# A change to a kernel

A Trainium2 kernel in raw Bass. Each change is traced through the code before it is run; then its result is given, and at the end why.

## The inputs

From the reference program:

~~~python
kernel_name = 'mk_flamingo_gated_d1_seqx_r2_970b48'
~~~

The reference program's inputs, by name, type and shape:

~~~text
x: float32 [2, 2048, 512]
ctx_1024: float32 [2, 77, 512]
mask_BxSxS2_ik0: int32 [2, 2048, 77]
g_xattn: float32 [1]
g_ffn: float32 [1]
L0_xattn_Wq: float32 [512, 512]
L0_xattn_bq: float32 [512]
L0_xattn_Wk: float32 [512, 512]
L0_xattn_bk: float32 [512]
L0_xattn_Wv: float32 [512, 512]
L0_xattn_bv: float32 [512]
L0_xattn_Wo: float32 [512, 512]
L0_xattn_bo: float32 [512]
L0_ffn_gate_w: float32 [8, 512]
L0_ffn_w1: float32 [8, 512, 2048]
L0_ffn_w2: float32 [8, 2048, 512]
~~~

## The kernel

This version passes the check below. Parts that the changes do not touch are left out, as marked.

~~~python
from contextlib import ExitStack
import numpy as np
import concourse.bass as bass
from concourse import mybir
F32 = mybir.dt.float32
F32R = mybir.dt.float32r
BF16 = mybir.dt.bfloat16
I32 = mybir.dt.int32
U32 = mybir.dt.uint32
ALU = mybir.AluOpType
ACT = mybir.ActivationFunctionType
AX = mybir.AxisListType
P = 128
BANK = 512
EPS = 1e-5
MASKED = -1.0e30
BITS = 30
STEPS = BITS // 2
def wait(eng, sem, value):
    if not isinstance(value, int) or value > 0:
        eng.wait_ge(sem, value)
class Tally:
    def __init__(self, sem):
        self.sem, self.n = sem, 0
    def mark(self, ins):
        ins.then_inc(self.sem, 1)
        self.n += 1
        return self.n
def flamingo_layer(nc, x, ctx_in, mask, g_xattn, g_ffn, Wq, bq, Wk, bk, Wv, bv, Wo, bo, gate_w, w1, w2, out):
    B, S, D = x.shape
    J = ctx_in.shape[1]
    E, _, F = w1.shape
    CAP = 2 * S // E
    KD = D // P
    KF = F // P
    TB = S // P
    NT = B * TB
    Q = 4
    NQ = NT // Q
    QB = NQ // B
    NC = CAP // P
    G = B * E
    BJ = B * J
    JE = J + E
    NV = 5
    SCALE = float(D) ** -0.5
# ... lines 47 to 50 left out
    xn_rows = nc.dram_tensor("xn_rows", [B * S, D], F32, kind="Internal").ap()
# ... lines 52 to 56 left out
    with whole:
        def sem(name):
            return whole.enter_context(nc.semaphore(name))
        def keep(name, shape, dt):
            return whole.enter_context(nc.sbuf_tensor(name, shape, dt))
        bank = [whole.enter_context(nc.psum_tensor(f"bank{i}", [P, BANK], F32)) for i in range(8)]
        ident = keep("ident", [P, P], F32)
# ... lines 64 to 67 left out
        values = keep("values", [P, B, TB, E, NV], BF16)
        gates = keep("gates", [P, 2], F32)
        logits = keep("logits", [P, B, TB, E], F32)
        chooser = ExitStack()
        def choice(name, dt, shape=(P, TB, E)):
            return chooser.enter_context(nc.sbuf_tensor(name, list(shape), dt))
# ... lines 74 to 93 left out
        def first(name, shape, dt):
            return early.enter_context(nc.sbuf_tensor(name, shape, dt))
        with early:
# ... lines 97 to 142 left out
            iota_i = first("iota_i", [P, P], I32)
        w1h = keep("w1h", [P, KF, KD, P], F32R)
        w1l = keep("w1l", [P, KF, KD, P], F32R)
        w2h = keep("w2h", [P, KF, D], F32R)
        w2l = keep("w2l", [P, KF, D], F32R)
        raw1 = keep("raw1", [P, 2, KD, P], F32)
        raw2 = keep("raw2", [P, 2, D], F32)
        xTh = keep("xTh", [P, B, KD, CAP], F32R)
        xTl = keep("xTl", [P, B, KD, CAP], F32R)
        hf = keep("hf", [P, 2, CAP], F32)
        hh = keep("hh", [P, 2, CAP], F32R)
        hl = keep("hl", [P, 2, CAP], F32R)
        xg = keep("xg", [P, 2, D], F32)
        onehot = keep("onehot", [P, TB, P], BF16)
        blockhot = keep("blockhot", [P, TB, NC], BF16)
        carried = keep("carried", [P, TB, NC, NV], BF16)
        got = keep("got", [P, NC, NV], F32)
        slot_gate = keep("slot_gate", [P, B, 2, NC], F32)
        slot_row = keep("slot_row", [P, B, NC], U32)
        consts = sem("consts")
        pool_start = sem("pool_start")
        lin = [sem(f"lin{i}") for i in range(7)]
        prep_full = sem("prep_full")
        prep_act = sem("prep_act")
        prep_dve = sem("prep_dve")
# ... lines 168 to 194 left out
        pexped = sem("pexped")
        bit_count = sem("bit_count")
        bit_total = sem("bit_total")
        pick_in = sem("pick_in")
        pick_sum = sem("pick_sum")
        chosen_all = sem("chosen_all")
        iotas = sem("iotas")
        w1_in = [sem(f"w1_in{i}") for i in range(2)]
        w2_in = [sem(f"w2_in{i}") for i in range(2)]
        w1_high = sem("w1_high")
        w2_high = sem("w2_high")
        w1_low = sem("w1_low")
        w2_low = sem("w2_low")
        hot = sem("hot")
        slots_sum = sem("slots_sum")
        slots_got = sem("slots_got")
        slots_own = sem("slots_own")
        slots_ready = sem("slots_ready")
        gathered = [sem(f"gathered{i}") for i in range(2)]
        gathers = sem("gathers")
        scatters = sem("scatters")
        x_turned = sem("x_turned")
        x_high = sem("x_high")
        x_split = sem("x_split")
        h_sum = sem("h_sum")
        h_act = sem("h_act")
        h_high = sem("h_high")
        h_split = sem("h_split")
        y_sum = sem("y_sum")
        y_act = sem("y_act")
        y_dve = sem("y_dve")
# ... lines 226 to 238 left out
        BC = 3 * KD
        needs_in = {"cols": (0, 5 * 16), "ctx": (1, 16), "turn_k": (2, 16), "qk": (3, 16), "turn_v": (4, 16),
                    "turn_o": (5, 16)}
        def wait_evacuated(eng, n):
            eng.wait_ge(prep_act, n // 2 + 1)
            if n >= 1:
                eng.wait_ge(prep_dve, (n + 1) // 2)
        def prep_pe(pe):
            pe.wait_ge(consts, 1)
            for n, (name, i, after) in enumerate(steps):
                bk = bank[n % 2]
                if name in needs_in:
                    which, value = needs_in[name]
                    pe.wait_ge(lin[which], value)
                if n >= 2:
                    pe.wait_ge(prep_act if n % 2 == 0 else prep_dve, n // 2)
                if after is not None:
                    wait_evacuated(pe, after)
# ... lines 257 to 306 left out
        def prep_out(eng, mine, is_act):
            def copy(dst, src, scale=None, bias=None):
                if is_act:
                    if bias is not None:
                        return eng.activation(dst, src, ACT.Identity, bias=bias)
                    return eng.activation(dst, src, ACT.Copy, scale=1.0 if scale is None else scale)
                if bias is not None:
                    return eng.tensor_scalar(dst, src, bias, None, ALU.add)
                if scale is not None:
                    return eng.tensor_scalar(dst, src, scale, None, ALU.mult)
                return eng.tensor_copy(dst, src)
# ... lines 318 to 372 left out
        T_BANKS = (2, 3, 4)
        O_BANKS = (bank[0], bank[1])
        SC_BANK, VG_BANK, CHOICE_BANK = bank[5], bank[6], bank[7]
        CHOOSE_FROM, PLACES = QB + 1, 4
        def turn_bank(turn):
            return bank[T_BANKS[turn_at[turn] % 3]]
        def pe_bank_free(pe, turn):
            wait(pe, turn_out, turn_at[turn] - 2)
        def attention_pe(pe, between):
            for it in range(NQ + 1):
# ... lines 383 to 420 left out
                for i in range(Q):
                    q = it - 1
                    if q >= 0:
                        b = q // QB
                        if i == 0:
                            if q == 0:
                                wait_evacuated(pe, len(steps) - 1)
                            pe.wait_ge(turn_out, turn_at["e", q, 0] + 1)
                            wait(pe, logit_out, q)
                        n = Q * q + i
                        wait(pe, added, n - 1)
                        pe.matmul(O_BANKS[n % 2][:, :], eT[:, q % 2, i * P:(i + 1) * P], vo[:, b, :],
                                  start=True, stop=True).then_inc(weighed, 1)
                        last = pe.matmul(VG_BANK[:, i * E:(i + 1) * E], eT[:, q % 2, i * P:(i + 1) * P], vg[:, b, :],
                                         start=True, stop=True)
# ... lines 436 to 438 left out
                    if i == 0 and q < NQ:
                        pe.wait_ge(turn_out, turn_at["s", q, 0] + 1)
                        wait(pe, sc_ready, q)
                        for t in range(Q):
                            last = pe.transpose(SC_BANK[:, t * JE:(t + 1) * JE], sT[:, q % 2, t * P:(t + 1) * P],
# ... lines 444 to 447 left out
        def attention_act(act):
            def sums(q):
                act.wait_ge(x_in[q % 3], 16 * (q // 3 + 1))
                wait(act, stats1, q)
                for i in range(Q):
                    last = act.activation(spare[:, i, :], x_s[:, q % 3, i, :], ACT.Copy,
                                          accum_out=xsum[:, q % 2, i:i + 1])
                last.then_inc(x_summed, 1)
                act.wait_ge(x_summed, q + 1)
                act.activation(xmean[:, q % 2, :], xsum[:, q % 2, :], ACT.Copy, scale=-1.0 / D).then_inc(mean_ready, 1)
            def squares(q):
                act.wait_ge(mean_ready, q + 1)
                wait(act, normed1, q - 1)
                for i in range(Q):
                    last = act.activation(spare[:, i, :], x_s[:, q % 3, i, :], ACT.Square,
                                          bias=xmean[:, q % 2, i:i + 1], accum_out=xvar[:, q % 2, i:i + 1])
                last.then_inc(stats1, 1)
            sums(0)
            for it in range(NQ + 1):
                q = it
                if q < NQ:
                    for i in range(Q):
                        act.wait_ge(turned, turn_at["x", q, i] + 1)
                        if q >= 2:
                            act.wait_ge(turned, turn_at["s", q - 2, 0] + 1)
                        act.activation(xT[:, q % 2, :, i * P:(i + 1) * P],
                                       turn_bank(("x", q, i))[:, :].rearrange("p (k t) -> p k t", k=KD), ACT.Copy)\
                           .then_inc(turn_out, 1)
                q = it - 1
                if q >= 0:
                    act.wait_ge(turned, turn_at["e", q, 0] + 1)
                    wait(act, routed, q - 1)
                    act.wait_ge(consts, 3)
                    act.activation(eT[0:J, q % 2, :], turn_bank(("e", q, 0))[0:J, :], ACT.Copy).then_inc(turn_out, 1)
                q = it
                if q < NQ:
                    squares(q)
                    act.wait_ge(turned, turn_at["s", q, 0] + 1)
                    wait(act, scored, q - 1)
                    act.activation(sT[:, q % 2, :], turn_bank(("s", q, 0))[0:JE, :], ACT.Copy).then_inc(turn_out, 1)
                    if q + 1 < NQ:
                        sums(q + 1)
                    act.wait_ge(smax_ready, q + 1)
                    if q >= 2:
                        act.wait_ge(turned, turn_at["e", q - 2, 0] + 1)
                        act.wait_ge(added, Q * (q - 1))
                    for i in range(Q):
                        last = act.activation(ex[:, q % 2, i, :], sc[:, q % 2, i, :], ACT.Exp,
                                              bias=smaxn[:, q % 2, i:i + 1], accum_out=rsum[:, q % 2, i:i + 1])
                    last.then_inc(exped, 1)
                if it == CHOOSE_FROM:
                    choice_act(act, 0)
        def attention_pool(pool):
            own = Tally(pool_own)
            def first_deviations(q):
                s = q % 2
                pool.wait_ge(stats1, q + 1)
                own.mark(pool.tensor_scalar(norm1[:, s, 0, :], xvar[:, s, :], 1.0 / D, EPS, ALU.mult, ALU.add))
                pool.wait_ge(pool_own, own.n)
                pool.tensor_tensor(norm1[:, s, 1, :], norm1[:, s, 0, :], powers[:, :], ALU.pow).then_inc(normed1, 1)
            def second_deviations(q):
                mv, nm, s = mv2, norm2, q % 2
                own.mark(pool.tensor_scalar(nm[:, s, 0, :], mv[:, s, :, 1], EPS, None, ALU.add))
                own.mark(pool.tensor_scalar(nm[:, s, 1, :], mv[:, s, :, 0], -1.0, None, ALU.mult))
                pool.wait_ge(pool_own, own.n)
                pool.tensor_tensor(nm[:, s, 2, :], nm[:, s, 0, :], powers[:, :], ALU.pow).then_inc(deviated2, 1)
                pool.wait_ge(deviated2, q + 1)
                own.mark(pool.tensor_tensor(nm[:, s, 3, :], nm[:, s, 1, :], nm[:, s, 2, :], ALU.mult))
                pool.wait_ge(pool_own, own.n)
            def mask_biases(q):
                if q == 0:
                    pool.wait_ge(mask_in, 16)
                    pool.wait_ge(prep_dve, 5)
                wait(pool, sc_ready, q - 1)
                wait(pool, mask_ready, q)
                own.mark(pool.tensor_scalar(mflag[:, :, :], mask_i[:, Q * q:Q * q + Q, :], 0.0, MASKED,
                                            ALU.is_equal, ALU.mult))
                pool.wait_ge(pool_own, own.n)
                pool.tensor_tensor(mbias[:, q % 2, :, :], mflag[:, :, :],
                                   cb[:, q // QB, :].unsqueeze(1).to_broadcast([P, Q, J]), ALU.add)\
                    .then_inc(mask_ready, 1)
# ... lines 529 to 547 left out
        def attention_dve(dve, own, between):
            def step(ins):
                own.mark(ins)
                dve.wait_ge(dve_own, own.n)
            def logits_out(q):
                s = q % 2
                dve.wait_ge(routed, q + 1)
                step(dve.tensor_tensor(lg1[:, 0, :, :], VG_BANK[:, 0:Q * E].rearrange("p (i e) -> p i e", i=Q),
                                       rinv[:, s, :].unsqueeze(2).to_broadcast([P, Q, E]), ALU.mult))
                step(dve.tensor_tensor(lg1[:, 1, :, :], lg1[:, 0, :, :], xg1[:, s, :, :], ALU.add))
                dve.wait_ge(deviated2, q + 1)
                dve.tensor_tensor(logits[:, q // QB, (q % QB) * Q:(q % QB) * Q + Q, :], lg1[:, 1, :, :],
                                  norm2[:, s, 2, :].unsqueeze(2).to_broadcast([P, Q, E]), ALU.mult)\
                   .then_inc(logit_out, 1)
            def weigh(q, i):
                n = Q * q + i
                if i == 0:
                    dve.wait_ge(exped, q + 1)
                    step(dve.reciprocal(rinv[:, q % 2, :], rsum[:, q % 2, :]))
                    if q >= 2:
                        dve.wait_ge(x1_out[q % 2], 16 * (q // 2))
                        dve.wait_ge(normed2, Q * (q - 1))
                dve.wait_ge(weighed, n + 1)
                dve.scalar_tensor_tensor(out=x1[:, q % 2, i, :], in0=O_BANKS[n % 2][:, :],
                                         scalar=rinv[:, q % 2, i:i + 1], in1=x_s[:, q % 3, i, :],
                                         op0=ALU.mult, op1=ALU.add).then_inc(added, 1)
            for it in range(NQ + 2):
# ... lines 575 to 581 left out
                if q < NQ:
# ... lines 583 to 589 left out
                    for i in range(Q):
                        last = dve.scalar_tensor_tensor(out=sc[:, q % 2, i, :], in0=bk[:, i, 0:J],
                                                        scalar=norm1[:, q % 2, 1, i:i + 1],
                                                        in1=mbias[:, q % 2, i, :], op0=ALU.mult, op1=ALU.add)
                        own.mark(last) if i < Q - 1 else last.then_inc(sc_ready, 1)
                    dve.wait_ge(sc_ready, q + 1)
                    dve.wait_ge(dve_own, own.n)
# ... lines 597 to 604 left out
                if 0 <= q < NQ:
# ... lines 606 to 611 left out
                    for i in range(Q):
                        last = dve.bn_aggr(mv2[:, q % 2, i, :], st2[:, i, :])
                        own.mark(last) if i < Q - 1 else last.then_inc(stats2, 1)
                between(it, 3)
        def rows_stored(eng):
            for i in range(2):
                eng.wait_ge(x1_out[i], 16 * (NQ // 2))
                eng.wait_ge(xn_out[i], 16 * (NQ // 2))
        NE = TB * E
        N_PIECES = STEPS + 3
        def flat(t):
            return t[:, :, :].rearrange("p t e -> p (t e)")
        def over_tiles(t):
            return t.unsqueeze(1).to_broadcast([P, TB, E])
        def tile_counts(dve, dst, flags):
            with nc.allow_low_precision(reason="counts up to 16"):
                return dve.tensor_reduce(dst, flags, AX.X, ALU.add)
        def choice_act(act, b):
            act.wait_ge(pdiff, b + 1)
            act.activation(flat(pexp), flat(prob), ACT.Exp).then_inc(pexped, 1)
        def choice_dve(dve, own, b, piece):
            def step(ins):
                own.mark(ins)
                dve.wait_ge(dve_own, own.n)
            over_e = [pstat[:, i, :].unsqueeze(2).to_broadcast([P, TB, E]) for i in range(3)]
            if piece == 0:
                dve.wait_ge(logit_out, QB * (b + 1))
                lg = logits[:, b, :, :]
                step(dve.tensor_reduce(pstat[:, 0, :], lg, AX.X, ALU.max))
                dve.tensor_tensor(prob[:, :, :], lg, over_e[0], ALU.subtract).then_inc(pdiff, 1)
                own.mark(dve.memset(found[:, 0, 3, :], 0.0))
                dve.wait_ge(pexped, b + 1)
                step(dve.tensor_reduce(pstat[:, 1, :], pexp[:, :, :], AX.X, ALU.add))
                step(dve.reciprocal(pstat[:, 2, :], pstat[:, 1, :]))
                step(dve.tensor_tensor(prob[:, :, :], pexp[:, :, :], over_e[2], ALU.mult))
            if 1 <= piece <= STEPS:
                s = piece - 1
                dve.wait_ge(bit_total, b * STEPS + s + 1)
                step(dve.scalar_tensor_tensor(out=found[:, s % 2, 0:3, :],
                                              in0=CHOICE_BANK[:, 0:3 * E].rearrange("p (c e) -> p c e", c=3),
                                              scalar=float(CAP), in1=cand[:, :, :].bitcast(F32),
                                              op0=ALU.is_ge, op1=ALU.mult))
                step(dve.tensor_reduce(found[:, 1 - s % 2, 3, :], found[:, s % 2, :, :].rearrange("p c e -> p e c"),
                                       AX.X, ALU.max))
            thr = found[:, STEPS % 2, 3, :]
            if piece < STEPS:
                s = piece
                step(dve.tensor_tensor(cand[:, :, :], bit_table[:, s, :, :],
                                       found[:, s % 2, 3, :].bitcast(I32).unsqueeze(1).to_broadcast([P, 3, E]),
                                       ALU.bitwise_or))
                step(dve.tensor_tensor(atleast[:, :, :, :], prob[:, :, :].unsqueeze(1).to_broadcast([P, 3, TB, E]),
                                       cand[:, :, :].bitcast(F32).unsqueeze(2).to_broadcast([P, 3, TB, E]),
                                       ALU.is_ge))
                tile_counts(dve, count[:, :, :], atleast[:, :, :, :].rearrange("p c t e -> p c e t"))\
                    .then_inc(bit_count, 1)
            elif piece == STEPS:
                step(dve.tensor_tensor(above[:, :, :], prob[:, :, :], over_tiles(thr), ALU.is_gt))
                step(dve.tensor_tensor(tied[:, :, :], prob[:, :, :], over_tiles(thr), ALU.is_equal))
                tile_counts(dve, count[:, 0, :], above[:, :, :].rearrange("p t e -> p e t")).then_inc(pick_in, 1)
                vals = values[:, b, :, :, :]
                step(dve.tensor_scalar(prob[:, :, :], prob[:, :, :], gates[:, 1:2], None, ALU.mult))
                step(dve.tensor_copy(vals[:, :, :, 2], prob[:, :, :]))
                step(dve.tensor_tensor(pexp[:, :, :], prob[:, :, :], vals[:, :, :, 2], ALU.subtract))
                step(dve.tensor_copy(vals[:, :, :, 3], pexp[:, :, :]))
                step(dve.tensor_tensor(vals[:, :, :, 4], pexp[:, :, :], vals[:, :, :, 3], ALU.subtract))
            elif piece == STEPS + 1:
                dve.wait_ge(pick_sum, 2 * b + 1)
                step(dve.tensor_scalar(need[:, :], CHOICE_BANK[:, NE:NE + E], -1.0, float(CAP), ALU.mult, ALU.add))
                step(dve.tensor_tensor(fits[:, :, :], CHOICE_BANK[:, 0:NE].rearrange("p (t e) -> p t e", t=TB),
                                       over_tiles(need[:, :]), ALU.is_lt))
                step(dve.tensor_tensor(fits[:, :, :], fits[:, :, :], tied[:, :, :], ALU.mult))
                dve.tensor_tensor(chosen[:, :, :], above[:, :, :], fits[:, :, :], ALU.add).then_inc(pick_in, 1)
                dve.wait_ge(pick_in, 2 * b + 2)
            elif piece == STEPS + 2:
                dve.wait_ge(pick_sum, 2 * b + 2)
                step(dve.tensor_copy(flat(place_i), CHOICE_BANK[:, 0:NE]))
                step(dve.tensor_scalar(flat(part_i), flat(place_i), P - 1, None, ALU.bitwise_and))
                step(dve.tensor_copy(slot_lo[:, b, :, :], part_i[:, :, :]))
                step(dve.tensor_scalar(flat(part_i), flat(place_i), 7, None, ALU.logical_shift_right))
                dve.scalar_tensor_tensor(out=slot_hi[:, b, :, :], in0=part_i[:, :, :], scalar=1.0,
                                         in1=chosen[:, :, :], op0=ALU.add, op1=ALU.mult).then_inc(chosen_all, 1)
                dve.wait_ge(chosen_all, b + 1)
        def running_place(pe, flags):
            d, f = CHOICE_BANK[:, 0:NE], flat(flags)
            for s in range(1, TB):
                pe.matmul(d[:, s * E:], ones_m[:, :], f[:, 0:(TB - s) * E], start=(s == 1), stop=False,
                          skip_group_check=True)
            return pe.matmul(d, below_m[:, :], f, start=False, stop=True, skip_group_check=True)
        def choice_pe(pe, b, piece):
            if piece < STEPS:
                if b == 0 and piece == 0:
                    pe.wait_ge(consts, CONSTS)
                pe.wait_ge(bit_count, b * STEPS + piece + 1)
                pe.matmul(CHOICE_BANK[:, 0:3 * E], ones_m[:, :], count[:, :, :].rearrange("p c e -> p (c e)"),
                          start=True, stop=True).then_inc(bit_total, 1)
            elif piece == STEPS:
                pe.wait_ge(pick_in, 2 * b + 1)
                running_place(pe, tied)
                pe.matmul(CHOICE_BANK[:, NE:NE + E], ones_m[:, :], count[:, 0, :], start=True, stop=True)\
                  .then_inc(pick_sum, 1)
            elif piece == STEPS + 1:
                pe.wait_ge(pick_in, 2 * b + 2)
                running_place(pe, chosen).then_inc(pick_sum, 1)
        def beside_attention(do):
            def between(it, place):
                at = (it - CHOOSE_FROM) * PLACES + place - 2
                if 0 <= at < N_PIECES:
                    do(0, at)
            return between
        H_BANKS = (bank[4], bank[5])
        Y_BANKS = (bank[0], bank[1], bank[2], bank[3])
        X_BANK, SLOT_BANK = bank[6], bank[7]
        LAG = 2
        AHEAD = 3
        def hidden_pe(pe, e, b, f, inside=None):
            n = e * 2 * KF + b * KF + f
            if f == 0:
                pe.wait_ge(x_split, (e * 2 + b + 1) * NC)
            if b == 0:
                pe.wait_ge(w1_low, e * KF + f + 1)
            wait(pe, h_act, n - 1)
            for k in range(KD):
                for wpart, xpart in ((w1h, xTh), (w1h, xTl), (w1l, xTh)):
                    last = pe.matmul(H_BANKS[f % 2][:, :], wpart[:, f, k, :], xpart[:, b, k, :],
                                     start=(k == 0 and wpart is w1h and xpart is xTh),
                                     stop=(k == KD - 1 and wpart is w1l))
                if k == 1 and inside is not None:
                    choice_pe(pe, 1, inside)
            last.then_inc(h_sum, 1)
        def output_pe(pe, e, b, f, inside=None):
# ... lines 742 to 745 left out
            if f == 0:
                wait(pe, y_act, (e * 2 + b) * 2)
                wait(pe, y_dve, (e * 2 + b) * 2)
            for c in range(NC):
                for hpart, wpart in ((hh, w2h), (hh, w2l), (hl, w2h)):
                    last = pe.matmul(Y_BANKS[c][:, :], hpart[:, f % 2, c * P:(c + 1) * P], wpart[:, f, :],
                                     start=(f == 0 and hpart is hh and wpart is w2h),
                                     stop=(f == KF - 1 and hpart is hl))
                if c == 0 and inside is not None:
                    choice_pe(pe, 1, inside)
            last.then_inc(y_sum, 1)
        def slots_pe(pe, g):
            pe.wait_ge(hot, g + 1)
            for t in range(TB):
                last = pe.matmul(SLOT_BANK[:, 0:NC * NV], onehot[:, t, :],
                                 carried[:, t, :, :].rearrange("p c v -> p (c v)"),
                                 start=(t == 0), stop=(t == TB - 1))
            last.then_inc(slots_sum, 1)
        def tokens_pe(pe, g, c):
            pe.wait_ge(gathered[c % 2], (g * 2 + c // 2 + 1) * 16)
            wait(pe, x_split, g * NC + c)
            for k in range(KD):
                last = pe.transpose(X_BANK[:, k * P:(k + 1) * P], xg[:, c % 2, k * P:(k + 1) * P], ident[:, :])
            last.then_inc(x_turned, 1)
        def hot_dve(dve, g, e, b):
            wait(dve, slots_sum, g)
            lo = slot_lo[:, b, :, bass.ds(e, 1)] if not isinstance(e, int) else slot_lo[:, b, :, e:e + 1]
            hi = slot_hi[:, b, :, bass.ds(e, 1)] if not isinstance(e, int) else slot_hi[:, b, :, e:e + 1]
            va = values[:, b, :, bass.ds(e, 1), :] if not isinstance(e, int) else values[:, b, :, e:e + 1, :]
            dve.tensor_tensor(onehot[:, :, :], iota_slot[:, :].unsqueeze(1).to_broadcast([P, TB, P]),
                              lo.to_broadcast([P, TB, P]), ALU.is_equal)
            dve.tensor_tensor(blockhot[:, :, :], iota_block[:, :].unsqueeze(1).to_broadcast([P, TB, NC]),
                              hi.to_broadcast([P, TB, NC]), ALU.is_equal).then_inc(slots_own, 1)
            dve.wait_ge(slots_own, g * 4 + 1)
            dve.tensor_tensor(carried[:, :, :, :], blockhot[:, :, :].unsqueeze(3).to_broadcast([P, TB, NC, NV]),
                              va.to_broadcast([P, TB, NC, NV]), ALU.mult).then_inc(hot, 1)
        def slots_dve(dve, g, b):
            dve.wait_ge(slots_sum, g + 1)
            dve.tensor_copy(got[:, :, :], SLOT_BANK[:, 0:NC * NV].rearrange("p (c v) -> p c v", c=NC))\
               .then_inc(slots_own, 1)
            dve.wait_ge(slots_own, g * 4 + 2)
            dve.tensor_tensor(slot_gate[:, b, 0, :], got[:, :, 3], got[:, :, 4], ALU.add).then_inc(slots_own, 1)
            dve.wait_ge(slots_own, g * 4 + 3)
            dve.tensor_tensor(slot_gate[:, b, 1, :], got[:, :, 2], slot_gate[:, b, 0, :], ALU.add)\
               .then_inc(slots_own, 1)
            for c in range(NC):
                wait(dve, scattered[c], (g - 1) * 16)
            dve.scalar_tensor_tensor(out=slot_row[:, b, :], in0=got[:, :, 0], scalar=float(P), in1=got[:, :, 1],
                                     op0=ALU.mult, op1=ALU.add).then_inc(slots_ready, 1)
        def split_tokens_dve(dve, g, b, c):
            dve.wait_ge(x_turned, g * NC + c + 1)
            src = X_BANK[:, :].rearrange("p (k t) -> p k t", k=KD)
            high, low = xTh[:, b, :, c * P:(c + 1) * P], xTl[:, b, :, c * P:(c + 1) * P]
            dve.tensor_copy(high, src).then_inc(x_high, 1)
            dve.wait_ge(x_high, g * NC + c + 1)
            dve.tensor_tensor(low, src, high.bitcast(F32), ALU.subtract).then_inc(x_split, 1)
        def split_hidden_dve(dve, e, b, f):
            n = e * 2 * KF + b * KF + f
            dve.wait_ge(h_act, n + 1)
            wait(dve, y_sum, n - 1)
            dve.tensor_copy(hh[:, f % 2, :], hf[:, f % 2, :]).then_inc(h_high, 1)
            dve.wait_ge(h_high, n + 1)
            dve.tensor_tensor(hl[:, f % 2, :], hf[:, f % 2, :], hh[:, f % 2, :].bitcast(F32), ALU.subtract)\
               .then_inc(h_split, 1)
        def gelu_act(act, e, b, f):
            n = e * 2 * KF + b * KF + f
            act.wait_ge(h_sum, n + 1)
            wait(act, h_split, n - 1)
            act.activation(hf[:, f % 2, :], H_BANKS[f % 2][:, :], ACT.Gelu).then_inc(h_act, 1)
        def output_rows(eng, e, b, c, done):
            g = e * 2 + b
            eng.wait_ge(y_sum, e * 2 * KF + (b + 1) * KF)
            wait(eng, scattered[c], g * 16)
            gate = slot_gate[:, b, 1, c:c + 1]
            if eng is nc.scalar:
                ins = eng.activation(y[:, c, :], Y_BANKS[c][:, :], ACT.Copy, scale=gate)
            else:
                ins = eng.tensor_scalar(y[:, c, :], Y_BANKS[c][:, :], gate, None, ALU.mult)
            ins.then_inc(done, 1)
        def weight_high_act(act, e, f):
            n = e * KF + f
            used = (e - 1) * 2 * KF + KF + f + 1
            wait(act, h_sum, used)
            wait(act, y_sum, used)
            act.wait_ge(w1_in[f % 2], e * (KF // 2) * 16 + (f // 2 + 1) * 16)
            act.activation(w1h[:, f, :, :], raw1[:, f % 2, :, :], ACT.Copy).then_inc(w1_high, 1)
            act.wait_ge(w2_in[f % 2], e * (KF // 2) * 16 + (f // 2 + 1) * 16)
            act.activation(w2h[:, f, :], raw2[:, f % 2, :], ACT.Copy).then_inc(w2_high, 1)
        def weight_low_pool(pool, e, f):
            n = e * KF + f
            pool.wait_ge(w1_high, n + 1)
            pool.tensor_tensor(w1l[:, f, :, :], raw1[:, f % 2, :, :], w1h[:, f, :, :].bitcast(F32), ALU.subtract)\
                .then_inc(w1_low, 1)
            pool.wait_ge(w2_high, n + 1)
            pool.tensor_tensor(w2l[:, f, :], raw2[:, f % 2, :], w2h[:, f, :].bitcast(F32), ALU.subtract)\
                .then_inc(w2_low, 1)
        def gather_pool(pool, g, b, c):
            pool.wait_ge(slots_ready, g + 1)
            wait(pool, x_turned, g * NC + c - 1)
            pool.sem_inc(gathers, 1)
            pool.indirect_dma_start(xg[:, c % 2, :], None, xn_rows,
                                    bass.IndirectOffsetOnAxis(ap=slot_row[:, b, c:c + 1], axis=0))\
                .then_inc(gathered[c % 2], 16)
        def scatter_pool(pool, e, b, c):
            g = e * 2 + b
            done, at = (y_act, c) if c < 2 else (y_dve, c - 2)
            pool.wait_ge(done, g * 2 + at + 1)
            for other in range(NC):
                wait(pool, scattered[other], g * 16)
            pool.sem_inc(scatters, 1)
            pool.indirect_dma_start(out_rows, bass.IndirectOffsetOnAxis(ap=slot_row[:, b, c:c + 1], axis=0),
                                    y[:, c, :], None, compute_op=ALU.add).then_inc(scattered[c], 16)
        USUAL = (1, 3, (4, 6, 8, 10), (6, 8, 10, 12))
        FIRST = (9, 10, (10, 11, 12, 13), (12, 13, 14, 15))
        CHOICE_PER_STEP = 2
        def next_group(e, b):
            return (e, 1) if b == 0 else (e + 1, 0)
        def plan(e, b):
            return FIRST if isinstance(e, int) and e == 0 and b == 0 else USUAL
        def choice_pieces(e, b, f):
            if isinstance(e, int) and e == 0 and b == 0 and f >= 0:
                return [n for n in range(f * CHOICE_PER_STEP, (f + 1) * CHOICE_PER_STEP) if n < N_PIECES]
            return []
        def new_weights(e, b, f, final):
            if isinstance(e, int) and e == 0 and b == 0:
                return [(0, f + AHEAD)] if f + AHEAD < KF else []
            if b == 0 and f < LAG and not (isinstance(e, int) and e == 0):
                return [(e, KF - LAG + f)]
            if b == 1 and f >= LAG and not final:
                return [(e + 1, f - LAG)]
            return []
        def expert_pe(pe, e, final):
            for b in range(B):
                end = final and b == B - 1
                ne, nb = next_group(e, b)
                g = e * 2 + b + 1
                hot_at, slots_at, gather_at, turn_at_f = plan(e, b)
                for f in range(KF):
                    late, soon = (choice_pieces(e, b, f - 1) + [None, None])[1], (choice_pieces(e, b, f) + [None])[0]
                    if f + 1 < KF:
                        hidden_pe(pe, e, b, f + 1, late)
                    if not end and f == slots_at:
                        slots_pe(pe, g)
                    for c in range(NC):
                        if not end and turn_at_f[c] == f:
                            tokens_pe(pe, g, c)
                    if f + 1 == KF and not end:
                        hidden_pe(pe, ne, nb, 0)
                    output_pe(pe, e, b, f, soon)
        def expert_dve(dve, own, e, final):
            for b in range(B):
# ... lines 897 to 900 left out
                for f in range(KF):
                    for piece in choice_pieces(e, b, f)[:1]:
                        choice_dve(dve, own, 1, piece)
                    if f + 1 < KF:
                        split_hidden_dve(dve, e, b, f + 1)
                    for piece in choice_pieces(e, b, f)[1:]:
                        choice_dve(dve, own, 1, piece)
                    if not end:
                        if f == hot_at:
# ... lines 910 to 912 left out
                        for c in range(NC):
                            if turn_at_f[c] == f:
                                split_tokens_dve(dve, g, nb, c)
                    if f + 1 == KF and not end:
                        split_hidden_dve(dve, ne, nb, 0)
                for c in (2, 3):
                    output_rows(dve, e, b, c, y_dve)
        def expert_act(act, e, final):
            for b in range(B):
                end = final and b == B - 1
                ne, nb = next_group(e, b)
                for f in range(KF):
                    if 0 in choice_pieces(e, b, f):
                        choice_act(act, 1)
                    if f + 1 < KF:
                        gelu_act(act, e, b, f + 1)
                    elif not end:
                        gelu_act(act, ne, nb, 0)
                    for chunk in new_weights(e, b, f, final):
                        weight_high_act(act, *chunk)
                for c in (0, 1):
                    output_rows(act, e, b, c, y_act)
        def expert_pool(pool, e, final):
            for b in range(B):
                end = final and b == B - 1
                ne, nb = next_group(e, b)
# ... lines 939 to 948 left out
        def load_weights(sp, e, f):
            n = e * KF + f
            wait(sp, w1_low, n - 1)
            sp.dma_start(raw1[:, f % 2, :, :], w1_v[e, :, :, f * P:(f + 1) * P] if isinstance(e, int) else
                         w1_v[bass.ds(e, 1), :, :, f * P:(f + 1) * P].rearrange("o p k f -> (o p) k f"))\
              .then_inc(w1_in[f % 2], 16)
            wait(sp, w2_low, n - 1)
            sp.dma_start(raw2[:, f % 2, :], w2_v[e, :, f, :] if isinstance(e, int) else
                         w2_v[bass.ds(e, 1), :, f, :].rearrange("o p d -> (o p) d"))\
              .then_inc(w2_in[f % 2], 16)
        CONSTS = 8
        @block.sync
        def _(sp):
            small = [(bias_rows[0:KD, :], bk.rearrange("(c p) -> c p", p=P)),
                     (bias_rows[KD:2 * KD, :], bv.rearrange("(c p) -> c p", p=P)),
                     (bias_rows[2 * KD:3 * KD, :], bq.rearrange("(c p) -> c p", p=P)),
                     (bo_all[:, :], bo.rearrange("(a d) -> a d", a=1).to_broadcast([J, D])),
                     (gate_raw[:, :], gate_w)]
            sp.dma_start(raw_k[:, :, :], Wk.rearrange("(c p) e -> p c e", p=P)).then_inc(lin[2], 16)
            for dst, src in small:
                sp.dma_start(dst, src).then_inc(lin[0], 16)
            sp.dma_start(ctx_raw[:, :, :], ctx_in.rearrange("b j d -> j b d")).then_inc(lin[1], 16)
            sp.dma_start(x_s[:, 0, :, :], x_q[0]).then_inc(x_in[0], 16)
# ... lines 972 to 994 left out
        def _(pool):
            pool.dma_start(gates_raw[:, 0:1], g_xattn.rearrange("(a o) -> a o", o=1).to_broadcast([P, 1]))\
                .then_inc(lin[6], 16)
            pool.dma_start(gates_raw[:, 1:2], g_ffn.rearrange("(a o) -> a o", o=1).to_broadcast([P, 1]))\
                .then_inc(lin[6], 16)
            pool.memset(ident[:, :], 0.0).then_inc(pool_start, 1)
            pool.memset(powers[:, :], -0.5).then_inc(pool_start, 1)
            pool.memset(vo[:, :, :], 0.0).then_inc(pool_start, 1)
            pool.memset(vg[:, :, :], 0.0).then_inc(pool_start, 1)
            pool.wait_ge(pool_start, 1)
            pool.affine_select(out=ident[:, :], in_=ident[:, :], compare_op=ALU.not_equal, fill=1.0, base=0,
                               pattern=[[-1, P]], channel_multiplier=1).then_inc(consts, 1)
            pool.memset(mean_m[:, :], 1.0 / D).then_inc(consts, 1)
            pool.wait_ge(pool_start, 4)
            pool.memset(eT[:, :, :], 0.0).then_inc(consts, 1)
            pool.memset(ones_m[:, :], 1.0).then_inc(consts, 1)
            pool.memset(below_m[:, :], 1.0).then_inc(pool_start, 1)
            for c in range(3):
# ... lines 1013 to 1025 left out
            expert_pool(pool, 0, False)
            with pool.Fori(1, E - 1) as e:
                expert_pool(pool, e, False)
            expert_pool(pool, E - 1, True)
        @block.scalar
        def _(act):
            act.wait_ge(lin[6], 32)
            act.activation(gates[:, :], gates_raw[:, :], ACT.Tanh).then_inc(gates_done, 1)
            prep_out(act, prep_act, True)
            attention_act(act)
            for f in range(AHEAD):
                weight_high_act(act, 0, f)
            gelu_act(act, 0, 0, 0)
            expert_act(act, 0, False)
            with act.Fori(1, E - 1) as e:
                expert_act(act, e, False)
            expert_act(act, E - 1, True)
        @block.vector
        def _(dve):
            own = Tally(dve_own)
            prep_out(dve, prep_dve, False)
            dve.wait_ge(iotas, 3)
            for b in range(B):
                own.mark(dve.tensor_copy(values[:, b, :, :, 0],
                                         vrow_i[:, b * TB:(b + 1) * TB].unsqueeze(2).to_broadcast([P, TB, E])))
                own.mark(dve.tensor_copy(values[:, b, :, :, 1],
                                         vpar_i[:, 0:1].unsqueeze(2).to_broadcast([P, TB, E])))
            own.mark(dve.tensor_copy(iota_slot[:, :], iota_i[:, :]))
            own.mark(dve.tensor_scalar(iota_block[:, :], iota_i[:, 0:NC], 1.0, None, ALU.add))
            dve.wait_ge(consts, CONSTS)
            for s in range(1, STEPS):
                own.mark(dve.tensor_scalar(bit_table[:, s, :, :], bit_table[:, 0, :, :], 2 * s, None,
                                           ALU.logical_shift_right))
            attention_dve(dve, own, beside_attention(lambda b, n: choice_dve(dve, own, b, n)))
            dve.wait_ge(logit_out, NQ)
            rows_stored(dve)
            hot_dve(dve, 0, 0, 0)
            slots_dve(dve, 0, 0)
            for c in range(NC):
                split_tokens_dve(dve, 0, 0, c)
            split_hidden_dve(dve, 0, 0, 0)
            expert_dve(dve, own, 0, False)
            with dve.Fori(1, E - 1) as e:
                expert_dve(dve, None, e, False)
            expert_dve(dve, None, E - 1, True)
        @block.tensor
        def _(pe):
            prep_pe(pe)
            attention_pe(pe, beside_attention(lambda b, n: choice_pe(pe, b, n)))
            slots_pe(pe, 0)
            for c in range(NC):
                tokens_pe(pe, 0, c)
            hidden_pe(pe, 0, 0, 0)
            expert_pe(pe, 0, False)
            with pe.Fori(1, E - 1) as e:
                expert_pe(pe, e, False)
            expert_pe(pe, E - 1, True)
INPUTS = ["x", "ctx_1024", "mask_BxSxS2_ik0", "g_xattn", "g_ffn", "L0_xattn_Wq", "L0_xattn_bq", "L0_xattn_Wk",
          "L0_xattn_bk", "L0_xattn_Wv", "L0_xattn_bv", "L0_xattn_Wo", "L0_xattn_bo", "L0_ffn_gate_w", "L0_ffn_w1",
          "L0_ffn_w2"]
def kernel(**inputs):
    import concourse.bacc as bacc
    from concourse.bass_utils import run_bass_kernel_spmd
    nc = bacc.Bacc("TRN2", target_bir_lowering=False, num_devices=1)
    arrays, args = {}, []
    for name in INPUTS:
        a = np.ascontiguousarray(inputs[name])
        arrays[f"in_{name}"] = a
        args.append(nc.dram_tensor(f"in_{name}", a.shape, mybir.dt.from_np(a.dtype), kind="ExternalInput").ap())
    shape = inputs["x"].shape
    args.append(nc.dram_tensor("layer_out", shape, F32, kind="ExternalOutput").ap())
    flamingo_layer(nc, *args)
    r = run_bass_kernel_spmd(nc, [arrays], core_ids=[0])
    return r.results[0]["layer_out"]
~~~

## The check

Each version is built for the chip and then run in the instruction-level simulator with its race detector on. The run must end, and the outputs must be finite and agree with the reference within bounds. A version can fail by a data race, a semaphore race, a deadlock, NaN or inf, wrong values, a read of memory that it has not written, or a refusal by the build. The simulator fills memory that was never written with NaN and refuses most reads of bytes that still belong to an earlier tile.

## Change 1, to the kernel above

~~~diff
--- before.py
+++ after.py
@@ -152,7 +152,8 @@
         hf = keep("hf", [P, 2, CAP], F32)
         hh = keep("hh", [P, 2, CAP], F32R)
         hl = keep("hl", [P, 2, CAP], F32R)
-        xg = keep("xg", [P, 2, D], F32)
+        xg = keep("xg", [P, NC, D], F32)
+        spare_gate = keep("spare_gate", [P, 1], F32)
         onehot = keep("onehot", [P, TB, P], BF16)
         blockhot = keep("blockhot", [P, TB, NC], BF16)
         carried = keep("carried", [P, TB, NC, NV], BF16)
@@ -210,7 +211,7 @@
         slots_got = sem("slots_got")
         slots_own = sem("slots_own")
         slots_ready = sem("slots_ready")
-        gathered = [sem(f"gathered{i}") for i in range(2)]
+        gathered = [sem(f"gathered{i}") for i in range(NC)]
         gathers = sem("gathers")
         scatters = sem("scatters")
         x_turned = sem("x_turned")
@@ -659,11 +660,16 @@
                 step(dve.tensor_tensor(cand[:, :, :], bit_table[:, s, :, :],
                                        found[:, s % 2, 3, :].bitcast(I32).unsqueeze(1).to_broadcast([P, 3, E]),
                                        ALU.bitwise_or))
-                step(dve.tensor_tensor(atleast[:, :, :, :], prob[:, :, :].unsqueeze(1).to_broadcast([P, 3, TB, E]),
-                                       cand[:, :, :].bitcast(F32).unsqueeze(2).to_broadcast([P, 3, TB, E]),
-                                       ALU.is_ge))
-                tile_counts(dve, count[:, :, :], atleast[:, :, :, :].rearrange("p c t e -> p c e t"))\
-                    .then_inc(bit_count, 1)
+                reach = dve.tensor_tensor(atleast[:, :, :, :], prob[:, :, :].unsqueeze(1).to_broadcast([P, 3, TB, E]),
+                                          cand[:, :, :].bitcast(F32).unsqueeze(2).to_broadcast([P, 3, TB, E]),
+                                          ALU.is_ge)
+                if b == 0:
+                    reach.then_inc(bit_count, 1)
+                else:
+                    step(reach)
+                if b == 1:
+                    tile_counts(dve, count[:, :, :], atleast[:, :, :, :].rearrange("p c t e -> p c e t"))\
+                        .then_inc(bit_count, 1)
             elif piece == STEPS:
                 step(dve.tensor_tensor(above[:, :, :], prob[:, :, :], over_tiles(thr), ALU.is_gt))
                 step(dve.tensor_tensor(tied[:, :, :], prob[:, :, :], over_tiles(thr), ALU.is_equal))
@@ -673,7 +679,6 @@
                 step(dve.tensor_copy(vals[:, :, :, 2], prob[:, :, :]))
                 step(dve.tensor_tensor(pexp[:, :, :], prob[:, :, :], vals[:, :, :, 2], ALU.subtract))
                 step(dve.tensor_copy(vals[:, :, :, 3], pexp[:, :, :]))
-                step(dve.tensor_tensor(vals[:, :, :, 4], pexp[:, :, :], vals[:, :, :, 3], ALU.subtract))
             elif piece == STEPS + 1:
                 dve.wait_ge(pick_sum, 2 * b + 1)
                 step(dve.tensor_scalar(need[:, :], CHOICE_BANK[:, NE:NE + E], -1.0, float(CAP), ALU.mult, ALU.add))
@@ -681,6 +686,8 @@
                                        over_tiles(need[:, :]), ALU.is_lt))
                 step(dve.tensor_tensor(fits[:, :, :], fits[:, :, :], tied[:, :, :], ALU.mult))
                 dve.tensor_tensor(chosen[:, :, :], above[:, :, :], fits[:, :, :], ALU.add).then_inc(pick_in, 1)
+                vals = values[:, b, :, :, :]
+                step(dve.tensor_tensor(vals[:, :, :, 4], pexp[:, :, :], vals[:, :, :, 3], ALU.subtract))
                 dve.wait_ge(pick_in, 2 * b + 2)
             elif piece == STEPS + 2:
                 dve.wait_ge(pick_sum, 2 * b + 2)
@@ -702,8 +709,15 @@
                 if b == 0 and piece == 0:
                     pe.wait_ge(consts, CONSTS)
                 pe.wait_ge(bit_count, b * STEPS + piece + 1)
-                pe.matmul(CHOICE_BANK[:, 0:3 * E], ones_m[:, :], count[:, :, :].rearrange("p c e -> p (c e)"),
-                          start=True, stop=True).then_inc(bit_total, 1)
+                total = CHOICE_BANK[:, 0:3 * E]
+                if b == 0:
+                    for t in range(TB):
+                        last = pe.matmul(total.rearrange("p (c e) -> p c e", c=3), ones_m[:, :], atleast[:, :, t, :],
+                                         start=(t == 0), stop=(t == TB - 1))
+                else:
+                    last = pe.matmul(total, ones_m[:, :], count[:, :, :].rearrange("p c e -> p (c e)"),
+                                     start=True, stop=True)
+                last.then_inc(bit_total, 1)
             elif piece == STEPS:
                 pe.wait_ge(pick_in, 2 * b + 1)
                 running_place(pe, tied)
@@ -720,7 +734,7 @@
             return between
         H_BANKS = (bank[4], bank[5])
         Y_BANKS = (bank[0], bank[1], bank[2], bank[3])
-        X_BANK, SLOT_BANK = bank[6], bank[7]
+        X_BANKS, SLOT_BANK = (bank[6], bank[7]), bank[7]
         LAG = 2
         AHEAD = 3
         def hidden_pe(pe, e, b, f, inside=None):
@@ -762,10 +776,10 @@
                                  start=(t == 0), stop=(t == TB - 1))
             last.then_inc(slots_sum, 1)
         def tokens_pe(pe, g, c):
-            pe.wait_ge(gathered[c % 2], (g * 2 + c // 2 + 1) * 16)
-            wait(pe, x_split, g * NC + c)
+            pe.wait_ge(gathered[c], (g + 1) * 16)
+            wait(pe, x_split, g * NC + c - 1)
             for k in range(KD):
-                last = pe.transpose(X_BANK[:, k * P:(k + 1) * P], xg[:, c % 2, k * P:(k + 1) * P], ident[:, :])
+                last = pe.transpose(X_BANKS[c % 2][:, k * P:(k + 1) * P], xg[:, c, k * P:(k + 1) * P], ident[:, :])
             last.then_inc(x_turned, 1)
         def hot_dve(dve, g, e, b):
             wait(dve, slots_sum, g)
@@ -794,7 +808,7 @@
                                      op0=ALU.mult, op1=ALU.add).then_inc(slots_ready, 1)
         def split_tokens_dve(dve, g, b, c):
             dve.wait_ge(x_turned, g * NC + c + 1)
-            src = X_BANK[:, :].rearrange("p (k t) -> p k t", k=KD)
+            src = X_BANKS[c % 2][:, :].rearrange("p (k t) -> p k t", k=KD)
             high, low = xTh[:, b, :, c * P:(c + 1) * P], xTl[:, b, :, c * P:(c + 1) * P]
             dve.tensor_copy(high, src).then_inc(x_high, 1)
             dve.wait_ge(x_high, g * NC + c + 1)
@@ -841,11 +855,11 @@
                 .then_inc(w2_low, 1)
         def gather_pool(pool, g, b, c):
             pool.wait_ge(slots_ready, g + 1)
-            wait(pool, x_turned, g * NC + c - 1)
+            wait(pool, x_turned, (g - 1) * NC + c + 1)
             pool.sem_inc(gathers, 1)
-            pool.indirect_dma_start(xg[:, c % 2, :], None, xn_rows,
+            pool.indirect_dma_start(xg[:, c, :], None, xn_rows,
                                     bass.IndirectOffsetOnAxis(ap=slot_row[:, b, c:c + 1], axis=0))\
-                .then_inc(gathered[c % 2], 16)
+                .then_inc(gathered[c], 16)
         def scatter_pool(pool, e, b, c):
             g = e * 2 + b
             done, at = (y_act, c) if c < 2 else (y_dve, c - 2)
@@ -864,7 +878,8 @@
             return FIRST if isinstance(e, int) and e == 0 and b == 0 else USUAL
         def choice_pieces(e, b, f):
             if isinstance(e, int) and e == 0 and b == 0 and f >= 0:
-                return [n for n in range(f * CHOICE_PER_STEP, (f + 1) * CHOICE_PER_STEP) if n < N_PIECES]
+                first = 1 + f * CHOICE_PER_STEP
+                return [n for n in range(first, first + CHOICE_PER_STEP) if n < N_PIECES]
             return []
         def new_weights(e, b, f, final):
             if isinstance(e, int) and e == 0 and b == 0:
@@ -922,8 +937,6 @@
                 end = final and b == B - 1
                 ne, nb = next_group(e, b)
                 for f in range(KF):
-                    if 0 in choice_pieces(e, b, f):
-                        choice_act(act, 1)
                     if f + 1 < KF:
                         gelu_act(act, e, b, f + 1)
                     elif not end:
@@ -1035,6 +1048,8 @@
             attention_act(act)
             for f in range(AHEAD):
                 weight_high_act(act, 0, f)
+            choice_act(act, 1)
+            act.activation(spare_gate[:, :], gates[:, 0:1], ACT.Gelu)
             gelu_act(act, 0, 0, 0)
             expert_act(act, 0, False)
             with act.Fori(1, E - 1) as e:
@@ -1061,6 +1076,7 @@
             rows_stored(dve)
             hot_dve(dve, 0, 0, 0)
             slots_dve(dve, 0, 0)
+            choice_dve(dve, own, 1, 0)
             for c in range(NC):
                 split_tokens_dve(dve, 0, 0, c)
             split_hidden_dve(dve, 0, 0, 0)
@@ -1075,6 +1091,7 @@
             slots_pe(pe, 0)
             for c in range(NC):
                 tokens_pe(pe, 0, c)
+            choice_pe(pe, 1, 0)
             hidden_pe(pe, 0, 0, 0)
             expert_pe(pe, 0, False)
             with pe.Fori(1, E - 1) as e:
~~~

### Trace

1. The diff, hunk by hunk.
- `xg` goes from 2 to `NC` slots; a new [P, 1] `spare_gate` appears.
- `gathered` goes from 2 to `NC` semaphores.
- `choice_dve`, pieces below `STEPS`: for b = 0 the compare `reach` increments `bit_count` itself and no count follows; for b = 1 the old form stays.
- The write of `vals[..., 4]` moves from piece `STEPS` to piece `STEPS + 1`.
- `choice_pe`: for b = 0, `TB` accumulating matmuls over `atleast` replace one over `count`.
- `X_BANK` = bank[6] becomes `X_BANKS` = (bank[6], bank[7]); `SLOT_BANK` stays bank[7], and `CHOICE_BANK` is bank[7] too.
- `tokens_pe`, `split_tokens_dve` and `gather_pool` use bank c % 2, slot c and semaphore c, with looser waits.
- `choice_pieces` starts at piece 1; `choice_act(act, 1)` leaves `expert_act`.
- ACT startup gains `choice_act(act, 1)` and a Gelu into `spare_gate`.
- DVE startup gains `choice_dve(dve, own, 1, 0)` after `slots_dve`; PE startup gains `choice_pe(pe, 1, 0)` after the four `tokens_pe`.

2. Sizes. `FIRST` reaches f = 15 and a token tile of `KD * P` columns fills a bank, so D = 512 and KF = 16 fit the code; c runs 0 to 3 and NC = 4. `xg` grows by 2 × 512 × 4 = 4096 bytes per partition and `spare_gate` by a few. The total cannot be formed, since many allocations are left out.

3. The b = 0 count on PE. Are bytes of `atleast` overwritten while PE reads them? Piece s + 1 on DVE first executes `dve.wait_ge(bit_total, b * STEPS + s + 1)`, and `bit_total` is incremented by the last matmul of the group. Matmuls complete in program order by the Trainium skill's TensorE page, so all `TB` reads are over. The matmuls start with `start=(t == 0)` and end at `t == TB - 1`, in one bank, on the same columns, so the sum over t is the old count. Output and moving operand are both [P, 3, E]. The dtype of `atleast` is on a line left out.

4. Does b = 0 still get `count` where it is read? Piece `STEPS` writes `count[:, 0, :]` by `tile_counts` and increments `pick_in`; PE reads only `count[:, 0, :]` there. For b = 1 the full count precedes `bit_count`. Closed. In b = 0 there is one `bit_count` increment per piece, 15 in all, so b = 1 piece 0 still waits for 16.

5. The moved low part. `pexp` holds the residue after piece `STEPS`, and nothing in piece `STEPS + 1` before the move writes it. The next writer is `choice_act(act, 1)`, behind `pdiff` ≥ 2, which DVE increments after the step's own wait. The value reaches `values` before `hot_dve`. Closed.

6. Slots of `xg`. Gather (g, c) waits `x_turned` ≥ (g − 1) · 4 + c + 1. For g = 0 this is at most 0 and is skipped, since no earlier group has used the slots. For g = 1, c = 0 it is 1, the transposes of (0, 0); for c = 3 it is 4. So slot c was read by the previous group. `tokens_pe` waits `gathered[c]` ≥ (g + 1) · 16, one DMA per group on that semaphore. The full 16 means landed data. This part holds.

7. Turn banks among tokens. `wait(pe, x_split, g * NC + c - 1)`: for g = 0, c = 2 it is 1, so (0, 0) has left bank 6; c = 3 waits 2, so (0, 1) has left bank 7. For g = 1, c = 0 it is 3, and (0, 2) has left bank 6. Against the other tenants of bank 7 the startup has to be followed separately.

8. Slots in bank 7. `slots_pe(pe, g)` writes bank 7; was the earlier group's c = 3 read out? `hidden_pe` at f = 0 of that group already waited `x_split` for all four on PE. And tokens c = 1 comes after `gathered`, which comes after `slots_ready`, which DVE increments after copying `got` from the bank. Ordered.

9. Startup, in bank 7, PE side. The order is `slots_pe(pe, 0)`, `tokens_pe(pe, 0, 0..3)`, `choice_pe(pe, 1, 0)`, `hidden_pe(pe, 0, 0, 0)`. Token tile 3 waits `gathered[3]` ≥ 16 and `x_split` ≥ 2, then its transposes fill all 512 columns of bank 7, and the last increments `x_turned` to 4. Next, `choice_pe(pe, 1, 0)` waits only `pe.wait_ge(bit_count, b * STEPS + piece + 1)`, that is 16, and then writes `CHOICE_BANK[:, 0:3 * E]`, columns of the same bank.

10. DVE side. The order is `slots_dve(dve, 0, 0)`, `choice_dve(dve, own, 1, 0)`, then `split_tokens_dve` for c = 0 to 3. The 16th `bit_count` increment comes from `choice_dve(..., 1, 0)`, issued before any split. Does 16 imply that tile 3 has been split? No: split 3 waits `x_turned` ≥ 4, then `dve.tensor_copy(high, src)` reads bank 7, and later `dve.tensor_tensor(low, src, ...)` reads it again. PE holds only `x_split` ≥ 2 and the old `bit_count` 16 at that time.

11. Can any other wait hold the matmul back? The wait for `x_split` ≥ 4 sits in `hidden_pe` at f = 0, behind `choice_pe`. In `choice_pe` the `consts` wait applies only to b = 0. So with `x_turned` = 4, PE writes columns 0 to 3E of bank 7 with `start=True` while DVE's two reads of tile 3 are pending. Nothing orders them either way. The Trainium skill's PSUM page says a TensorE write and a VectorE read on one bank and quadrant at once raise a collision, disjoint columns or not; here the columns overlap. If the matmul lands first, tokens of tile 3 also get count values in place of x. This is a race on every schedule.

12. Could DVE block earlier, so that the run hangs first? Piece 0 for b = 1 waits `logit_out` for both batches, then `pexped` ≥ 2, given by the moved `choice_act(act, 1)`, which waits `pdiff` ≥ 2 from this same DVE piece. ACT reaches it after three `weight_high_act`, whose loads depend on Pool's low parts; Pool's order is left out. Gathers need `slots_ready`, which precedes the piece. No cycle shows.

13. The later choice pieces. f = 0 gives 1 and 2, f = 7 gives 15 and 16, f = 8 gives 17. PE runs piece 1 inside `output_pe` at f = 0 and piece 16 inside `hidden_pe` issued at f = 8. `slots_pe` for g = 1 is at f = 10, after `hot_at` = 9 on DVE. Bank 7 is free of choices by then.

14. The new Gelu reads `gates[:, 0:1]`, written by ACT's own Tanh at the start; `spare_gate` is never read. Whether ACT has waited for `gates_done` is on lines left out, so this stays open.

15. Weighing. The slot, count and `values` moves close. The certain fault is the bank 7 conflict at startup: PE's `choice_pe(pe, 1, 0)` against DVE's split of token tile 3, with only `bit_count` 16 in between. It is met before the expert loop. Unseen space and dtypes leave a small chance of refusal. The forecast is a data race.

Verdict before the run: it fails with a data race (chance of passing: 4 in 100).

### Result

The version failed with a data race.

~~~text
PsumBankConflict: PSUM bank conflict (core 0): DVE READ(bank7) and the earlier PE WRITE(bank7) both use PSUM bank 7, partitions 0-31, and nothing orders them: the earlier instruction is PE instruction #735 and engine DVE is only synchronized with PE instructions through #734.
Prior Instruction I-4887 :  PE Matmult wait:S[bit_count]>=16 out=[dt.float32@bank7_set:[[512, 128], [1, 24]]] in=[dt.bfloat16@count_set:[[24, 128], [1, 24]], dt.bfloat16@ones_m_set:[[128, 128], [1, 128]]] start_tensor_calc=True stop_tensor_calc=True tile_size=(128, 128) tile_position=(0, 0)  update:S[bit_total]++1
Current Instruction I-2931 : DVE TensorCopy wait:S[x_turned]>=4 out=[dt.float32r@xTh_set+384:[[4096, 128], [512, 4], [1, 128]]] in=[dt.float32@bank7_set:[[512, 128], [1, 512]]]  update:S[x_high]++1
~~~

## Trying a fix

Steps 9 to 11 found this fault: PE instruction #735 is `choice_pe(pe, 1, 0)`, waiting only `bit_count` ≥ 16, and the DVE TensorCopy at `x_turned` ≥ 4 is token tile 3's split. PE must wait for all `NC` splits before that matmul.

~~~diff
--- before.py
+++ after.py
@@ -1092,4 +1092,5 @@
             for c in range(NC):
                 tokens_pe(pe, 0, c)
+            pe.wait_ge(x_split, NC)
             choice_pe(pe, 1, 0)
             hidden_pe(pe, 0, 0, 0)
~~~

`x_split` reaches 4 only after DVE has read tile 3 twice, so PE's matmul follows both reads; its sums stay in bank 7 until piece 1 reads them. DVE's splits need nothing from that matmul, so no cycle arises, and `hidden_pe` takes the same wait next. Later `tokens_pe` groups come after the choices. What remains is a second fault in left-out lines, such as the order around `gates` or Pool's startup, which the first may have hidden. Chance of passing: 90 in 100.

The patched version passed the check.

The pass confirms that `pe.wait_ge(x_split, NC)` orders the choice matmul behind DVE's reads of tile 3 and that no second fault stops the check; the patched version was not run on a chip. It cures the fault. It gives up only the overlap of that matmul with the splits, and the early piece 0 stays. By the printed code the call could also stand after `hidden_pe(pe, 0, 0, 0)`, which takes the same wait; that form was not run. No run tested the other hunks alone.

## Why change 1 failed

The rule that decides the case comes from the message, and the Trainium skill's PSUM page states it for the chip: a TensorE write and a VectorE read together in one bank and quadrant collide. Before the change token tiles used only bank[6], and piece 0 of b = 1 ran in the expert loop, behind the `x_split` wait of `hidden_pe`. On a chip, which was not tried, the failing version would be exposed.

The trace in hindsight. The forecast was right, by the right cause. Steps 9 to 11 decided it, and they hold. Recounted: 15 `bit_count` increments for b = 0 make 16 the first b = 1 value, and 24 = 3 * E gives E = 8. The patched version's pass settles, in the simulator, the open doubts on space, on the `atleast` operand and on the Gelu's read of `gates`. Step 12 rested partly on left-out Pool lines, and step 14 on left-out ACT lines. The trace named no second fault, and the runs showed none.

To carry over. When a PSUM bank gains a second tenant, check for each two accesses to it by different engines in one quadrant that waits, together with program order, put one after the other has completed; here a wait on `x_split` gives that order and the wait on `bit_count` does not.
